# DLRM tower: eight 1000-row embedding lookups moved to one-hot matmuls on the TensorEngine, with the Gram spreading re-split across engines

A Trainium2 kernel in raw Bass, reviewed for correctness before it was run.

## The reference

~~~python
import numpy as np
import jax
import jax.numpy as jnp
def _softmax(x, axis=-1):
    return jax.nn.softmax(x, axis=axis)
def _gelu(x):
    return jax.nn.gelu(x, approximate=True)
def _silu(x):
    return jax.nn.silu(x)
def _sigmoid(x):
    return jax.nn.sigmoid(x)
def _layernorm(x, axis=-1, eps=1e-05):
    m = jnp.mean(x, axis=axis, keepdims=True)
    v = jnp.var(x, axis=axis, keepdims=True)
    return (x - m) / jnp.sqrt(v + eps)
def _scatter_add(tgt, idx, src, axis=0):
    return tgt.at[idx].add(src)
def _segment_sum(src, seg, n):
    return jax.ops.segment_sum(src, seg, n)
kernel_name = 'mk_dlrm_tower_d1_rec_r8_a22263'
def setup_inputs(seed: int=0):
    np.random.seed(seed)
    _w = jnp.asarray
    def _rec_inputs():
        import jax
        import jax.numpy as jnp
        _tk = jax.random.key(seed)
        ids = jnp.stack([jax.random.randint(jax.random.fold_in(_tk, 200 + f), (512,), 0, v, jnp.int32) for f, v in enumerate([1250, 1000, 1250, 125000, 12500, 1000, 12500, 12500, 1250, 1250, 1250, 1000, 12500, 1250, 12500, 1250, 1000, 1000, 1250, 12500, 12500, 12500, 1000, 1250, 1000, 1000])], axis=1)
        tbl_0 = 0.05 * jax.random.normal(jax.random.fold_in(_tk, 500 + 0), (1250, 128), jnp.float32)
        tbl_1 = 0.05 * jax.random.normal(jax.random.fold_in(_tk, 500 + 1), (1000, 128), jnp.float32)
        tbl_2 = 0.05 * jax.random.normal(jax.random.fold_in(_tk, 500 + 2), (1250, 128), jnp.float32)
        tbl_3 = 0.05 * jax.random.normal(jax.random.fold_in(_tk, 500 + 3), (125000, 128), jnp.float32)
        tbl_4 = 0.05 * jax.random.normal(jax.random.fold_in(_tk, 500 + 4), (12500, 128), jnp.float32)
        tbl_5 = 0.05 * jax.random.normal(jax.random.fold_in(_tk, 500 + 5), (1000, 128), jnp.float32)
        tbl_6 = 0.05 * jax.random.normal(jax.random.fold_in(_tk, 500 + 6), (12500, 128), jnp.float32)
        tbl_7 = 0.05 * jax.random.normal(jax.random.fold_in(_tk, 500 + 7), (12500, 128), jnp.float32)
        tbl_8 = 0.05 * jax.random.normal(jax.random.fold_in(_tk, 500 + 8), (1250, 128), jnp.float32)
        tbl_9 = 0.05 * jax.random.normal(jax.random.fold_in(_tk, 500 + 9), (1250, 128), jnp.float32)
        tbl_10 = 0.05 * jax.random.normal(jax.random.fold_in(_tk, 500 + 10), (1250, 128), jnp.float32)
        tbl_11 = 0.05 * jax.random.normal(jax.random.fold_in(_tk, 500 + 11), (1000, 128), jnp.float32)
        tbl_12 = 0.05 * jax.random.normal(jax.random.fold_in(_tk, 500 + 12), (12500, 128), jnp.float32)
        tbl_13 = 0.05 * jax.random.normal(jax.random.fold_in(_tk, 500 + 13), (1250, 128), jnp.float32)
        tbl_14 = 0.05 * jax.random.normal(jax.random.fold_in(_tk, 500 + 14), (12500, 128), jnp.float32)
        tbl_15 = 0.05 * jax.random.normal(jax.random.fold_in(_tk, 500 + 15), (1250, 128), jnp.float32)
        tbl_16 = 0.05 * jax.random.normal(jax.random.fold_in(_tk, 500 + 16), (1000, 128), jnp.float32)
        tbl_17 = 0.05 * jax.random.normal(jax.random.fold_in(_tk, 500 + 17), (1000, 128), jnp.float32)
        tbl_18 = 0.05 * jax.random.normal(jax.random.fold_in(_tk, 500 + 18), (1250, 128), jnp.float32)
        tbl_19 = 0.05 * jax.random.normal(jax.random.fold_in(_tk, 500 + 19), (12500, 128), jnp.float32)
        tbl_20 = 0.05 * jax.random.normal(jax.random.fold_in(_tk, 500 + 20), (12500, 128), jnp.float32)
        tbl_21 = 0.05 * jax.random.normal(jax.random.fold_in(_tk, 500 + 21), (12500, 128), jnp.float32)
        tbl_22 = 0.05 * jax.random.normal(jax.random.fold_in(_tk, 500 + 22), (1000, 128), jnp.float32)
        tbl_23 = 0.05 * jax.random.normal(jax.random.fold_in(_tk, 500 + 23), (1250, 128), jnp.float32)
        tbl_24 = 0.05 * jax.random.normal(jax.random.fold_in(_tk, 500 + 24), (1000, 128), jnp.float32)
        tbl_25 = 0.05 * jax.random.normal(jax.random.fold_in(_tk, 500 + 25), (1000, 128), jnp.float32)
        _rk = jax.random.fold_in(_tk, 7)
        r_dense_features = -0.000520686 + 1.00062 * jax.random.normal(jax.random.fold_in(_rk, 101), (512, 128), jnp.float32)
        W_top1 = 0.0405887 * jax.random.normal(jax.random.fold_in(_tk, 801), (607, 512), jnp.float32)
        W_top2 = 0.0441942 * jax.random.normal(jax.random.fold_in(_tk, 802), (512, 256), jnp.float32)
        W_top3 = 0.0625 * jax.random.normal(jax.random.fold_in(_tk, 803), (256, 1), jnp.float32)
        b_top1 = jnp.zeros((512,), jnp.float32)
        b_top2 = jnp.zeros((256,), jnp.float32)
        return (r_dense_features, ids, tbl_0, tbl_1, tbl_2, tbl_3, tbl_4, tbl_5, tbl_6, tbl_7, tbl_8, tbl_9, tbl_10, tbl_11, tbl_12, tbl_13, tbl_14, tbl_15, tbl_16, tbl_17, tbl_18, tbl_19, tbl_20, tbl_21, tbl_22, tbl_23, tbl_24, tbl_25, W_top1, b_top1, W_top2, b_top2, W_top3)
    r_dense_features, ids, tbl_0, tbl_1, tbl_2, tbl_3, tbl_4, tbl_5, tbl_6, tbl_7, tbl_8, tbl_9, tbl_10, tbl_11, tbl_12, tbl_13, tbl_14, tbl_15, tbl_16, tbl_17, tbl_18, tbl_19, tbl_20, tbl_21, tbl_22, tbl_23, tbl_24, tbl_25, W_top1, b_top1, W_top2, b_top2, W_top3 = _rec_inputs()
    def _L0_rec_setup():
        import jax, jax.numpy as jnp
        import numpy as np
        F = 26
        N = F + 1
        _TRIU_I, _TRIU_J = np.triu_indices(N, k=1)
        key = jax.random.key(seed)
        k1, k2 = jax.random.split(key)
        B, D = (2048, 128)
        dense_features = jax.random.normal(k1, (B, D), dtype=jnp.float32)
        sparse_features = jax.random.normal(k2, (B, F, D), dtype=jnp.float32)
        return {'dense_features': dense_features, 'sparse_features': sparse_features}
    _L0_rec_all = _L0_rec_setup()
    _L0_rec_in = {k: v for k, v in _L0_rec_all.items() if k in ()}
    del _L0_rec_all
    return {'r_dense_features': r_dense_features, 'ids': ids, 'tbl_0': tbl_0, 'tbl_1': tbl_1, 'tbl_2': tbl_2, 'tbl_3': tbl_3, 'tbl_4': tbl_4, 'tbl_5': tbl_5, 'tbl_6': tbl_6, 'tbl_7': tbl_7, 'tbl_8': tbl_8, 'tbl_9': tbl_9, 'tbl_10': tbl_10, 'tbl_11': tbl_11, 'tbl_12': tbl_12, 'tbl_13': tbl_13, 'tbl_14': tbl_14, 'tbl_15': tbl_15, 'tbl_16': tbl_16, 'tbl_17': tbl_17, 'tbl_18': tbl_18, 'tbl_19': tbl_19, 'tbl_20': tbl_20, 'tbl_21': tbl_21, 'tbl_22': tbl_22, 'tbl_23': tbl_23, 'tbl_24': tbl_24, 'tbl_25': tbl_25, 'W_top1': W_top1, 'b_top1': b_top1, 'W_top2': W_top2, 'b_top2': b_top2, 'W_top3': W_top3}
def reference(r_dense_features, ids, tbl_0, tbl_1, tbl_2, tbl_3, tbl_4, tbl_5, tbl_6, tbl_7, tbl_8, tbl_9, tbl_10, tbl_11, tbl_12, tbl_13, tbl_14, tbl_15, tbl_16, tbl_17, tbl_18, tbl_19, tbl_20, tbl_21, tbl_22, tbl_23, tbl_24, tbl_25, W_top1, b_top1, W_top2, b_top2, W_top3):
    import jax
    import jax.numpy as jnp
    def _L0_rec_ref(dense_features, sparse_features):
        import jax, jax.numpy as jnp
        import numpy as np
        F = 26
        N = F + 1
        _TRIU_I, _TRIU_J = np.triu_indices(N, k=1)
        combined = jnp.concatenate([dense_features[:, None, :], sparse_features], axis=1)
        interactions = jnp.einsum('bnd,bmd->bnm', combined, combined)
        interactions_flat = interactions[:, _TRIU_I, _TRIU_J]
        return jnp.concatenate([dense_features, interactions_flat], axis=1)
    e = jnp.stack([tbl_0[ids[:, 0]], tbl_1[ids[:, 1]], tbl_2[ids[:, 2]], tbl_3[ids[:, 3]], tbl_4[ids[:, 4]], tbl_5[ids[:, 5]], tbl_6[ids[:, 6]], tbl_7[ids[:, 7]], tbl_8[ids[:, 8]], tbl_9[ids[:, 9]], tbl_10[ids[:, 10]], tbl_11[ids[:, 11]], tbl_12[ids[:, 12]], tbl_13[ids[:, 13]], tbl_14[ids[:, 14]], tbl_15[ids[:, 15]], tbl_16[ids[:, 16]], tbl_17[ids[:, 17]], tbl_18[ids[:, 18]], tbl_19[ids[:, 19]], tbl_20[ids[:, 20]], tbl_21[ids[:, 21]], tbl_22[ids[:, 22]], tbl_23[ids[:, 23]], tbl_24[ids[:, 24]], tbl_25[ids[:, 25]]], axis=1)
    z = _L0_rec_ref(r_dense_features, e)
    z = z.reshape(z.shape[0], -1)
    h = jnp.concatenate([z, r_dense_features], axis=1)
    h = jnp.maximum(h @ W_top1 + b_top1, 0.0)
    h = jnp.maximum(h @ W_top2 + b_top2, 0.0)
    y = h @ W_top3
    return y
_drawn_inputs = setup_inputs
def setup_inputs(seed=0):
    import zlib
    import numpy as np
    out = dict(_drawn_inputs(seed))
    spreads = {'b_top1': (0.0, 0.1), 'b_top2': (0.0, 0.1)}
    factors = {}
    for name, (base, spread) in spreads.items():
        noise = np.random.default_rng([zlib.crc32(name.encode()), seed]).standard_normal(out[name].shape)
        drawn = base * np.exp(spread * noise) if base else spread * noise
        out[name] = jnp.asarray(drawn.astype(out[name].dtype))
    for name, factor in factors.items():
        out[name] = (out[name] * factor).astype(out[name].dtype)
    return out
~~~

## The kernel before

This version passed the check below.

~~~python
from contextlib import ExitStack
import concourse.bass as bass
from concourse import mybir
F32 = mybir.dt.float32
I32 = mybir.dt.int32
ALU = mybir.AluOpType
ACT = mybir.ActivationFunctionType
P = 128
Q = 32
NQ = P // Q
HALF = Q // 2
FIELDS = 26
N = FIELDS + 1
COLS = N - 1
RUN = -(-COLS // NQ)
GROUPS = [(0, 4), (4, 4), (8, 4), (12, 4), (16, 4), (20, 4), (24, 2), (26, 1)]
OPEN = 1
PER_ENGINE = len(GROUPS) // 2
def quadrant_columns(g):
    return min(RUN, COLS - RUN * g)
def pair_row(c, k):
    return c * N - c * (c + 1) // 2 + k - c - 1
def dlrm(nc, dense, ids, tables, w1, b1, w2, b2, w3, out):
    batch = dense.shape[0]
    tiles = batch // P
    pairs = tiles // 2
    n1, n2 = w1.shape[1], w2.shape[1]
    t1, t2 = n1 // P, n2 // P
    npair = N * (N - 1) // 2
    dense_v = dense.rearrange("(p t) d -> p t d", t=tiles)
    ids_v = ids.rearrange("(p t) f -> p t f", t=tiles)
    ctx = ExitStack()
    with ctx:
        def sb(name, shape, dt=F32):
            return ctx.enter_context(nc.sbuf_tensor(name, shape, dt))
        def bank(name):
            return ctx.enter_context(nc.psum_tensor(name, [P, 512], F32))
        def sem(name):
            return ctx.enter_context(nc.semaphore(name))
        ids_ring = sb("ids_ring", [P, 2, FIELDS], I32)
        rows = sb("rows", [P, 2, N, P])
        vecs = sb("vecs", [P, P, N])
        dense_t = sb("dense_t", [P, P])
        pair_dots = sb("pair_dots", [P, RUN, P])
        w_pair = sb("w_pair", [P, RUN, n1])
        w_dense = sb("w_dense", [P, n1])
        w_again = sb("w_again", [P, n1])
        w2_sb = sb("w2_sb", [P, t1, n2])
        w3_sb = sb("w3_sb", [P, t2])
        b1_sb = sb("b1_sb", [P, t1])
        b2_sb = sb("b2_sb", [P, t2])
        h1 = sb("h1", [P, t1, P])
        h2 = sb("h2", [P, t2, P])
        y_sb = sb("y_sb", [P, tiles])
        ident = sb("ident", [P, P])
        turned = [bank(f"turned{i}") for i in range(2)]
        gram = [bank(f"gram{i}") for i in range(2)]
        acc = [bank(f"acc{i}") for i in range(2)]
        ids_loaded = [sem(f"ids_loaded{s}") for s in range(2)]
        dense_loaded = [sem(f"dense_loaded{s}") for s in range(2)]
        gathered = [[sem(f"gathered{s}_{f}") for f in range(FIELDS)] for s in range(2)]
        weights_cleared = sem("weights_cleared")
        weights_loaded = sem("weights_loaded")
        again_loaded = sem("again_loaded")
        weights_summed = sem("weights_summed")
        tiles_begun = sem("tiles_begun")
        ident_cleared = sem("ident_cleared")
        ident_ready = sem("ident_ready")
        grams_cleared = sem("grams_cleared")
        transposed = [sem(f"transposed{s}") for s in range(2)]
        placed = [sem("placed_by_vector"), sem("placed_by_scalar")]
        gram_done = sem("gram_done")
        spread = [sem("spread_by_scalar"), sem("spread_by_vector")]
        layer1_done = sem("layer1_done")
        relu1 = [sem("relu1_by_scalar"), sem("relu1_by_vector")]
        layer2_done = sem("layer2_done")
        relu2 = [sem("relu2_by_scalar"), sem("relu2_by_vector")]
        layer3_done = sem("layer3_done")
        y_kept = sem("y_kept")
        stored = sem("stored")
        block = ctx.enter_context(nc.Block())
        @block.sync
        def _(sp):
            with sp.Fori(0, pairs) as i:
                for s in range(2):
                    sp.wait_ge(transposed[s], i * len(GROUPS) + OPEN)
                    t = i * 2 + s
                    sp.dma_start(ids_ring[:, s, :], ids_v[:, bass.ds(t, 1), :]).then_inc(ids_loaded[s], 16)
                    sp.dma_start(rows[:, s, 0, :], dense_v[:, bass.ds(t, 1), :]).then_inc(dense_loaded[s], 16)
            sp.wait_ge(y_kept, tiles + OPEN)
            sp.dma_start(out.rearrange("(p t) o -> p (t o)", t=tiles), y_sb[:, :]).then_inc(stored, 16)
            sp.wait_ge(stored, 16)
        @block.gpsimd
        def _(pool):
            pool.memset(ident[:, :], 0.0).then_inc(ident_cleared, 1)
            pool.wait_ge(ident_cleared, 1)
            pool.affine_select(out=ident[:, :], in_=ident[:, :], compare_op=ALU.not_equal, fill=1.0, base=0,
                               pattern=[[-1, P]], channel_multiplier=1).then_inc(ident_ready, 1)
            with pool.Fori(0, pairs) as i:
                for s in range(2):
                    pool.wait_ge(ids_loaded[s], i * 16 + 16)
                    pool.sem_inc(tiles_begun, 1)
                    for f in range(FIELDS):
                        pool.indirect_dma_start(
                            out=rows[:, s, f + 1, :], out_offset=None, in_=tables[f],
                            in_offset=bass.IndirectOffsetOnAxis(ap=ids_ring[:, s, f:f + 1], axis=0),
                        ).then_inc(gathered[s][f], 16)
        def place(eng, copy, e, i, s):
            for m in range(PER_ENGINE):
                first, many = GROUPS[2 * m + e]
                eng.wait_ge(transposed[s], i * len(GROUPS) + OPEN + 2 * m + e + 1)
                src = turned[e][:, 0:many * P].rearrange("d (n p) -> d n p", n=many)
                if first == 0:
                    copy(dense_t[:, :], src[:, 0, :])
                copy(vecs[:, :, first:first + many].rearrange("d p n -> d n p"), src).then_inc(placed[e], 1)
        def spread_half(eng, copy, h, t):
            eng.wait_ge(gram_done, t * 2 + h + 1)
            for q in range(NQ):
                for g in range(NQ):
                    w = quadrant_columns(g)
                    src = gram[h][Q * q:Q * q + Q, 0:HALF * COLS].rearrange("k (p c) -> k c p", c=COLS)
                    last = copy(pair_dots[Q * g:Q * g + Q, 0:w, Q * q + HALF * h:Q * q + HALF * h + HALF],
                                src[:, RUN * g:RUN * g + w, :])
            last.then_inc(spread[h], 1)
        @block.vector
        def _(dve):
            for opened in (placed[0], spread[1], y_kept):
                dve.sem_inc(opened, OPEN)
            dve.memset(w_pair[:, :, :], 0.0).then_inc(weights_cleared, 1)
            for h in range(2):
                dve.memset(gram[h][:, :], 0.0).then_inc(grams_cleared, 1)
            dve.wait_ge(again_loaded, 32)
            dve.tensor_tensor(w_dense[:, :], w_dense[:, :], w_again[:, :], ALU.add).then_inc(weights_summed, 1)
            with dve.Fori(0, pairs) as i:
                for s in range(2):
                    t = i * 2 + s
                    place(dve, dve.tensor_copy, 0, i, s)
                    spread_half(dve, dve.tensor_copy, 1, t)
                    dve.wait_ge(layer1_done, t * 2 + 2)
                    for b in range(t1 // 2):
                        last = dve.tensor_scalar(h1[:, t1 // 2 + b, :], acc[1][:, b * P:(b + 1) * P],
                                                 b1_sb[:, t1 // 2 + b:t1 // 2 + b + 1], 0.0, ALU.add, ALU.max)
                    last.then_inc(relu1[1], 1)
                    dve.wait_ge(layer2_done, t * 2 + 2)
                    dve.tensor_scalar(h2[:, 1, :], acc[1][:, 0:P], b2_sb[:, 1:2], 0.0, ALU.add,
                                      ALU.max).then_inc(relu2[1], 1)
                    dve.wait_ge(layer3_done, t + 1)
                    dve.tensor_copy(y_sb[:, bass.ds(t, 1)], acc[0][:, P:P + 1]).then_inc(y_kept, 1)
        @block.scalar
        def _(act):
            for opened in (placed[1], spread[0]):
                act.sem_inc(opened, OPEN)
            act.dma_start(w_dense[:, :], w1[0:P, :]).then_inc(again_loaded, 16)
            act.dma_start(w_again[:, :], w1[P + npair:P + npair + P, :]).then_inc(again_loaded, 16)
            act.dma_start(b1_sb[:, :], b1.rearrange("(u p) -> p u", p=P), allow_slow_non_contiguous=True).then_inc(weights_loaded, 16)
            act.dma_start(b2_sb[:, :], b2.rearrange("(u p) -> p u", p=P), allow_slow_non_contiguous=True).then_inc(weights_loaded, 16)
            act.dma_start(w3_sb[:, :], w3.rearrange("(u p) o -> p (u o)", p=P), allow_slow_non_contiguous=True).then_inc(weights_loaded, 16)
            act.dma_start(w2_sb[:, :, :], w2.rearrange("(u p) n -> p u n", p=P)).then_inc(weights_loaded, 16)
            act.wait_ge(weights_cleared, 1)
            for c in range(COLS):
                g, j = c // RUN, c % RUN
                r = P + pair_row(c, c + 1)
                act.dma_start(w_pair[Q * g + c + 1:Q * g + N, j, :],
                              w1[r:r + N - 1 - c, :]).then_inc(weights_loaded, 16)
            act.wait_ge(weights_loaded, (4 + COLS) * 16)
            def copy(dst, src):
                return act.activation(dst, src, ACT.Copy)
            with act.Fori(0, pairs) as i:
                for s in range(2):
                    t = i * 2 + s
                    place(act, copy, 1, i, s)
                    spread_half(act, copy, 0, t)
                    act.wait_ge(layer1_done, t * 2 + 1)
                    for b in range(t1 // 2):
                        last = act.activation(h1[:, b, :], acc[0][:, b * P:(b + 1) * P], ACT.Relu,
                                              bias=b1_sb[:, b:b + 1])
                    last.then_inc(relu1[0], 1)
                    act.wait_ge(layer2_done, t * 2 + 1)
                    act.activation(h2[:, 0, :], acc[0][:, 0:P], ACT.Relu,
                                   bias=b2_sb[:, 0:1]).then_inc(relu2[0], 1)
        @block.tensor
        def _(pe):
            for opened in transposed:
                pe.sem_inc(opened, OPEN)
            pe.wait_ge(ident_ready, 1)
            pe.wait_ge(grams_cleared, 2)
            def transposes(i, s, t):
                for n, (first, many) in enumerate(GROUPS):
                    pe.wait_ge(placed[n % 2], t * PER_ENGINE + OPEN + n // 2)
                    for v in range(first, first + many):
                        if v == 0:
                            pe.wait_ge(dense_loaded[s], i * 16 + 16)
                        else:
                            pe.wait_ge(gathered[s][v - 1], i * 16 + 16)
                        last = pe.transpose(turned[n % 2][:, (v - first) * P:(v - first + 1) * P],
                                            rows[:, s, v, :], ident[:, :])
                    last.then_inc(transposed[s], 1)
            def grams(t):
                for e in range(2):
                    pe.wait_ge(placed[e], t * PER_ENGINE + OPEN + PER_ENGINE)
                for h in range(2):
                    pe.wait_ge(spread[h], t + OPEN)
                    for m in range(HALF):
                        for q in range(NQ):
                            p = Q * q + HALF * h + m
                            last = pe.matmul(gram[h][Q * q:Q * q + N, m * COLS:(m + 1) * COLS],
                                             vecs[:, p, :], vecs[:, p, 0:COLS], start=True, stop=True)
                    last.then_inc(gram_done, 1)
            def layers(t):
                for h in range(2):
                    pe.wait_ge(spread[h], t + OPEN + 1)
                pe.wait_ge(y_kept, t + OPEN)
                for u in range(t1):
                    a, col = acc[u // (t1 // 2)], u % (t1 // 2) * P
                    units = slice(u * P, (u + 1) * P)
                    pe.matmul(a[:, col:col + P], w_dense[:, units], dense_t[:, :], start=True, stop=False)
                    for j in range(RUN):
                        k = Q * sum(j < quadrant_columns(g) for g in range(NQ))
                        last = pe.matmul(a[:, col:col + P], w_pair[0:k, j, units], pair_dots[0:k, j, :],
                                         start=False, stop=(j == RUN - 1))
                    if u % (t1 // 2) == t1 // 2 - 1:
                        last.then_inc(layer1_done, 1)
                for e in range(2):
                    pe.wait_ge(relu1[e], t + 1)
                for v in range(t2):
                    for u in range(t1):
                        last = pe.matmul(acc[v][:, 0:P], w2_sb[:, u, v * P:(v + 1) * P], h1[:, u, :],
                                         start=(u == 0), stop=(u == t1 - 1))
                    last.then_inc(layer2_done, 1)
                for e in range(2):
                    pe.wait_ge(relu2[e], t + 1)
                for v in range(t2):
                    last = pe.matmul(acc[0][:, P:P + 1], h2[:, v, :], w3_sb[:, v:v + 1],
                                     start=(v == 0), stop=(v == t2 - 1))
                last.then_inc(layer3_done, 1)
            with pe.Fori(0, pairs) as i:
                for s in range(2):
                    t = i * 2 + s
                    transposes(i, s, t)
                    grams(t)
                    if s == 0:
                        pe.wait_ge(weights_summed, 1)
                        pe.wait_ge(weights_loaded, (4 + COLS) * 16)
                    layers(t)
def kernel(**inputs):
    import numpy as _np
    import concourse.bacc as _bacc
    from concourse.bass_utils import run_bass_kernel_spmd as _run
    nc = _bacc.Bacc("TRN2", target_bir_lowering=False, num_devices=1)
    arrays, args = {}, {}
    for name in inputs:
        a = _np.ascontiguousarray(inputs[name])
        arrays[f"in_{name}_dram"] = a
        args[name] = nc.dram_tensor(f"in_{name}_dram", a.shape, mybir.dt.from_np(a.dtype),
                                    kind="ExternalInput").ap()
    batch = inputs["r_dense_features"].shape[0]
    out = nc.dram_tensor("out_dram", (batch, 1), F32, kind="ExternalOutput").ap()
    dlrm(nc, args["r_dense_features"], args["ids"], [args[f"tbl_{f}"] for f in range(FIELDS)],
         args["W_top1"], args["b_top1"], args["W_top2"], args["b_top2"], args["W_top3"], out)
    r = _run(nc, [arrays], core_ids=[0])
    return r.results[0]["out_dram"]
~~~

## The change

The eight 1000-row tables are no longer fetched by indirect DMA. Each is loaded whole as 125 partitions by 8 chunks and split into a float32r high part and remainder. One-hot matrices, built by comparing broadcast ids with row numbers, then select the rows, which stay in `found` already transposed. The remaining 18 fields are still gathered. Each Gram bank is now spread by both engines, two quadrants each, and the layers start their dense and first-half matmuls earlier, with layers 2 and 3 in two further PSUM banks.

~~~diff
--- before.py
+++ after.py
@@ -1,8 +1,10 @@
 from contextlib import ExitStack
 import concourse.bass as bass
 from concourse import mybir
 F32 = mybir.dt.float32
+F32R = mybir.dt.float32r
+F16 = mybir.dt.float16
 I32 = mybir.dt.int32
 ALU = mybir.AluOpType
 ACT = mybir.ActivationFunctionType
 P = 128
@@ -12,9 +14,13 @@
 FIELDS = 26
 N = FIELDS + 1
 COLS = N - 1
 RUN = -(-COLS // NQ)
-GROUPS = [(0, 4), (4, 4), (8, 4), (12, 4), (16, 4), (20, 4), (24, 2), (26, 1)]
+FOUND = [1, 5, 11, 16, 17, 22, 24, 25]
+CHUNKS = 8
+GROUPS = [(0, 2), (3, 3), (7, 4), (11, 1), (13, 4), (19, 2), (21, 2), (24, 1)]
+PICKED = [(0, 2, 2, 4), (2, 12, 1, 1), (3, 17, 2, 1), (5, 23, 1, 1), (6, 25, 2, 1)]
+GATHERED = [v - 1 for first, many in GROUPS for v in range(first, first + many) if v]
 OPEN = 1
 PER_ENGINE = len(GROUPS) // 2
 def quadrant_columns(g):
     return min(RUN, COLS - RUN * g)
@@ -52,14 +58,41 @@
         h1 = sb("h1", [P, t1, P])
         h2 = sb("h2", [P, t2, P])
         y_sb = sb("y_sb", [P, tiles])
         ident = sb("ident", [P, P])
+        ident16 = sb("ident16", [P, P], F16)
+        height = tables[FOUND[0]].shape[0] // CHUNKS
+        ids_all = sb("ids_all", [P, tiles, FIELDS], I32)
+        ids16 = sb("ids16", [P, tiles, len(FOUND)], F16)
+        row_int = sb("row_int", [P, CHUNKS], I32)
+        row = sb("row", [P, CHUNKS])
+        table = sb("table", [height, 2, CHUNKS * P])
+        high = sb("high", [height, 2, CHUNKS * P], F32R)
+        low = sb("low", [height, 2, CHUNKS * P], F32R)
+        wanted = sb("wanted", [P, 2, batch], F16)
+        onehot = sb("onehot", [height, 2, CHUNKS, batch], F32R)
+        found = sb("found", [P, len(FOUND), batch])
         turned = [bank(f"turned{i}") for i in range(2)]
         gram = [bank(f"gram{i}") for i in range(2)]
         acc = [bank(f"acc{i}") for i in range(2)]
+        top = [bank(f"top{i}") for i in range(2)]
+        spread_ids, picked_rows = acc, top
         ids_loaded = [sem(f"ids_loaded{s}") for s in range(2)]
         dense_loaded = [sem(f"dense_loaded{s}") for s in range(2)]
         gathered = [[sem(f"gathered{s}_{f}") for f in range(FIELDS)] for s in range(2)]
+        all_ids_loaded = sem("all_ids_loaded")
+        ids16_made = sem("ids16_made")
+        rows_numbered = sem("rows_numbered")
+        row_made = sem("row_made")
+        ident16_made = sem("ident16_made")
+        table_loaded = [sem(f"table_loaded{s}") for s in range(2)]
+        ids_spread = sem("ids_spread")
+        wanted_made = sem("wanted_made")
+        high_made = sem("high_made")
+        low_made = sem("low_made")
+        onehot_made = sem("onehot_made")
+        row_picked = sem("row_picked")
+        found_kept = sem("found_kept")
         weights_cleared = sem("weights_cleared")
         weights_loaded = sem("weights_loaded")
         again_loaded = sem("again_loaded")
         weights_summed = sem("weights_summed")
@@ -68,10 +101,11 @@
         ident_ready = sem("ident_ready")
         grams_cleared = sem("grams_cleared")
         transposed = [sem(f"transposed{s}") for s in range(2)]
         placed = [sem("placed_by_vector"), sem("placed_by_scalar")]
+        found_placed = sem("found_placed")
         gram_done = sem("gram_done")
-        spread = [sem("spread_by_scalar"), sem("spread_by_vector")]
+        spread = [sem("spread_by_vector"), sem("spread_by_scalar")]
         layer1_done = sem("layer1_done")
         relu1 = [sem("relu1_by_scalar"), sem("relu1_by_vector")]
         layer2_done = sem("layer2_done")
         relu2 = [sem("relu2_by_scalar"), sem("relu2_by_vector")]
@@ -80,9 +114,21 @@
         stored = sem("stored")
         block = ctx.enter_context(nc.Block())
         @block.sync
         def _(sp):
-            with sp.Fori(0, pairs) as i:
+            sp.dma_start(ids_all[:, :, :], ids.rearrange("(p t) f -> p t f", t=tiles)).then_inc(all_ids_loaded, 16)
+            def load_table(m):
+                if m >= 2:
+                    sp.wait_ge(low_made, m - 1)
+                sp.dma_start(table[:, m % 2, :], tables[FOUND[m]].rearrange("(p c) d -> p (c d)", c=CHUNKS)
+                             ).then_inc(table_loaded[m % 2], 16)
+            load_table(0)
+            for s in range(2):
+                sp.dma_start(ids_ring[:, s, :], ids_v[:, s, :]).then_inc(ids_loaded[s], 16)
+                sp.dma_start(rows[:, s, 0, :], dense_v[:, s, :]).then_inc(dense_loaded[s], 16)
+            for m in range(1, len(FOUND)):
+                load_table(m)
+            with sp.Fori(1, pairs) as i:
                 for s in range(2):
                     sp.wait_ge(transposed[s], i * len(GROUPS) + OPEN)
                     t = i * 2 + s
                     sp.dma_start(ids_ring[:, s, :], ids_v[:, bass.ds(t, 1), :]).then_inc(ids_loaded[s], 16)
@@ -95,13 +141,15 @@
             pool.memset(ident[:, :], 0.0).then_inc(ident_cleared, 1)
             pool.wait_ge(ident_cleared, 1)
             pool.affine_select(out=ident[:, :], in_=ident[:, :], compare_op=ALU.not_equal, fill=1.0, base=0,
                                pattern=[[-1, P]], channel_multiplier=1).then_inc(ident_ready, 1)
+            pool.iota(row_int[:, :], pattern=[[1, CHUNKS]], base=0,
+                      channel_multiplier=CHUNKS).then_inc(rows_numbered, 1)
             with pool.Fori(0, pairs) as i:
                 for s in range(2):
                     pool.wait_ge(ids_loaded[s], i * 16 + 16)
                     pool.sem_inc(tiles_begun, 1)
-                    for f in range(FIELDS):
+                    for f in GATHERED:
                         pool.indirect_dma_start(
                             out=rows[:, s, f + 1, :], out_offset=None, in_=tables[f],
                             in_offset=bass.IndirectOffsetOnAxis(ap=ids_ring[:, s, f:f + 1], axis=0),
                         ).then_inc(gathered[s][f], 16)
@@ -112,44 +160,64 @@
                 src = turned[e][:, 0:many * P].rearrange("d (n p) -> d n p", n=many)
                 if first == 0:
                     copy(dense_t[:, :], src[:, 0, :])
                 copy(vecs[:, :, first:first + many].rearrange("d p n -> d n p"), src).then_inc(placed[e], 1)
-        def spread_half(eng, copy, h, t):
-            eng.wait_ge(gram_done, t * 2 + h + 1)
-            for q in range(NQ):
-                for g in range(NQ):
-                    w = quadrant_columns(g)
+        def spread_columns(eng, copy, e, t):
+            for h in range(2):
+                eng.wait_ge(gram_done, t * 2 + OPEN + h + 1)
+                for q in (2 * e, 2 * e + 1):
                     src = gram[h][Q * q:Q * q + Q, 0:HALF * COLS].rearrange("k (p c) -> k c p", c=COLS)
-                    last = copy(pair_dots[Q * g:Q * g + Q, 0:w, Q * q + HALF * h:Q * q + HALF * h + HALF],
-                                src[:, RUN * g:RUN * g + w, :])
-            last.then_inc(spread[h], 1)
+                    for g in range(NQ):
+                        w = quadrant_columns(g)
+                        last = copy(pair_dots[Q * g:Q * g + Q, 0:w, Q * q + HALF * h:Q * q + HALF * h + HALF],
+                                    src[:, RUN * g:RUN * g + w, :])
+                last.then_inc(spread[e], 1)
         @block.vector
         def _(dve):
-            for opened in (placed[0], spread[1], y_kept):
+            for opened in (placed[0], spread[0], y_kept):
                 dve.sem_inc(opened, OPEN)
             dve.memset(w_pair[:, :, :], 0.0).then_inc(weights_cleared, 1)
             for h in range(2):
                 dve.memset(gram[h][:, :], 0.0).then_inc(grams_cleared, 1)
+            dve.wait_ge(ident_ready, 1)
+            dve.tensor_copy(ident16[:, :], ident[:, :]).then_inc(ident16_made, 1)
+            dve.wait_ge(rows_numbered, 1)
+            dve.tensor_copy(row[:, :], row_int[:, :]).then_inc(row_made, 1)
+            dve.wait_ge(all_ids_loaded, 16)
+            for m, f in enumerate(FOUND):
+                last = dve.tensor_copy(ids16[:, :, m], ids_all[:, :, f])
+            last.then_inc(ids16_made, 1)
+            dve.wait_ge(row_made, 1)
+            for m in range(len(FOUND)):
+                dve.wait_ge(high_made, m + 1)
+                if m >= 2:
+                    dve.wait_ge(row_picked, m - 1)
+                dve.tensor_tensor(low[:, m % 2, :], table[:, m % 2, :], high[:, m % 2, :],
+                                  ALU.subtract).then_inc(low_made, 1)
+                dve.wait_ge(wanted_made, m + 1)
+                for c in range(CHUNKS):
+                    dve.tensor_scalar(onehot[:, m % 2, c, :], wanted[0:height, m % 2, :], row[0:height, c:c + 1],
+                                      None, ALU.is_equal).then_inc(onehot_made, 1)
             dve.wait_ge(again_loaded, 32)
             dve.tensor_tensor(w_dense[:, :], w_dense[:, :], w_again[:, :], ALU.add).then_inc(weights_summed, 1)
             with dve.Fori(0, pairs) as i:
                 for s in range(2):
                     t = i * 2 + s
                     place(dve, dve.tensor_copy, 0, i, s)
-                    spread_half(dve, dve.tensor_copy, 1, t)
+                    spread_columns(dve, dve.tensor_copy, 0, t)
                     dve.wait_ge(layer1_done, t * 2 + 2)
                     for b in range(t1 // 2):
                         last = dve.tensor_scalar(h1[:, t1 // 2 + b, :], acc[1][:, b * P:(b + 1) * P],
                                                  b1_sb[:, t1 // 2 + b:t1 // 2 + b + 1], 0.0, ALU.add, ALU.max)
                     last.then_inc(relu1[1], 1)
                     dve.wait_ge(layer2_done, t * 2 + 2)
-                    dve.tensor_scalar(h2[:, 1, :], acc[1][:, 0:P], b2_sb[:, 1:2], 0.0, ALU.add,
+                    dve.tensor_scalar(h2[:, 1, :], top[1][:, 0:P], b2_sb[:, 1:2], 0.0, ALU.add,
                                       ALU.max).then_inc(relu2[1], 1)
                     dve.wait_ge(layer3_done, t + 1)
-                    dve.tensor_copy(y_sb[:, bass.ds(t, 1)], acc[0][:, P:P + 1]).then_inc(y_kept, 1)
+                    dve.tensor_copy(y_sb[:, bass.ds(t, 1)], top[0][:, P:P + 1]).then_inc(y_kept, 1)
         @block.scalar
         def _(act):
-            for opened in (placed[1], spread[0]):
+            for opened in (placed[1], spread[1]):
                 act.sem_inc(opened, OPEN)
             act.dma_start(w_dense[:, :], w1[0:P, :]).then_inc(again_loaded, 16)
             act.dma_start(w_again[:, :], w1[P + npair:P + npair + P, :]).then_inc(again_loaded, 16)
             act.dma_start(b1_sb[:, :], b1.rearrange("(u p) -> p u", p=P), allow_slow_non_contiguous=True).then_inc(weights_loaded, 16)
@@ -164,27 +232,70 @@
                               w1[r:r + N - 1 - c, :]).then_inc(weights_loaded, 16)
             act.wait_ge(weights_loaded, (4 + COLS) * 16)
             def copy(dst, src):
                 return act.activation(dst, src, ACT.Copy)
+            for m in range(len(FOUND) + 1):
+                if m < len(FOUND):
+                    act.wait_ge(ids_spread, m + 1)
+                    if m >= 2:
+                        act.wait_ge(onehot_made, (m - 1) * CHUNKS)
+                    copy(wanted[:, m % 2, :], spread_ids[m % 2][:, :]).then_inc(wanted_made, 1)
+                    act.wait_ge(table_loaded[m % 2], m // 2 * 16 + 16)
+                    if m >= 2:
+                        act.wait_ge(row_picked, m - 1)
+                    copy(high[:, m % 2, :], table[:, m % 2, :]).then_inc(high_made, 1)
+                if m >= 1:
+                    act.wait_ge(row_picked, m)
+                    copy(found[:, m - 1, :], picked_rows[(m - 1) % 2][:, :]).then_inc(found_kept, 1)
             with act.Fori(0, pairs) as i:
                 for s in range(2):
                     t = i * 2 + s
+                    act.wait_ge(gram_done, t * 2 + OPEN)
+                    for m, first, many, step in PICKED:
+                        last = copy(vecs[:, :, first:first + (many - 1) * step + 1:step].rearrange("d p n -> d n p"),
+                                    found[:, m:m + many, bass.ds(t * P, P)])
+                    last.then_inc(found_placed, 1)
                     place(act, copy, 1, i, s)
-                    spread_half(act, copy, 0, t)
+                    spread_columns(act, copy, 1, t)
                     act.wait_ge(layer1_done, t * 2 + 1)
                     for b in range(t1 // 2):
                         last = act.activation(h1[:, b, :], acc[0][:, b * P:(b + 1) * P], ACT.Relu,
                                               bias=b1_sb[:, b:b + 1])
                     last.then_inc(relu1[0], 1)
                     act.wait_ge(layer2_done, t * 2 + 1)
-                    act.activation(h2[:, 0, :], acc[0][:, 0:P], ACT.Relu,
+                    act.activation(h2[:, 0, :], top[0][:, 0:P], ACT.Relu,
                                    bias=b2_sb[:, 0:1]).then_inc(relu2[0], 1)
         @block.tensor
         def _(pe):
-            for opened in transposed:
+            for opened in (*transposed, gram_done):
                 pe.sem_inc(opened, OPEN)
             pe.wait_ge(ident_ready, 1)
             pe.wait_ge(grams_cleared, 2)
+            def spread_id(m):
+                if m >= 2:
+                    pe.wait_ge(wanted_made, m - 1)
+                for t in range(tiles):
+                    last = pe.matmul(spread_ids[m % 2][:, t * P:(t + 1) * P],
+                                     ids16[:, t, m:m + 1].to_broadcast([P, P]), ident16[:, :], start=True, stop=True)
+                last.then_inc(ids_spread, 1)
+            def pick(m):
+                pe.wait_ge(low_made, m + 1)
+                if m >= 2:
+                    pe.wait_ge(found_kept, m - 1)
+                for c in range(CHUNKS):
+                    pe.wait_ge(onehot_made, m * CHUNKS + c + 1)
+                    for n, part in enumerate((high, low)):
+                        last = pe.matmul(picked_rows[m % 2][:, :], part[:, m % 2, c * P:(c + 1) * P],
+                                         onehot[:, m % 2, c, :], start=(c == 0 and n == 0),
+                                         stop=(c == CHUNKS - 1 and n == 1))
+                last.then_inc(row_picked, 1)
+            pe.wait_ge(ident16_made, 1)
+            pe.wait_ge(ids16_made, 1)
+            spread_id(0)
+            for m in range(len(FOUND)):
+                if m + 1 < len(FOUND):
+                    spread_id(m + 1)
+                pick(m)
             def transposes(i, s, t):
                 for n, (first, many) in enumerate(GROUPS):
                     pe.wait_ge(placed[n % 2], t * PER_ENGINE + OPEN + n // 2)
                     for v in range(first, first + many):
@@ -197,41 +308,48 @@
                     last.then_inc(transposed[s], 1)
             def grams(t):
                 for e in range(2):
                     pe.wait_ge(placed[e], t * PER_ENGINE + OPEN + PER_ENGINE)
+                pe.wait_ge(found_placed, t + 1)
                 for h in range(2):
-                    pe.wait_ge(spread[h], t + OPEN)
+                    for e in range(2):
+                        pe.wait_ge(spread[e], t * 2 + OPEN + h)
                     for m in range(HALF):
                         for q in range(NQ):
                             p = Q * q + HALF * h + m
                             last = pe.matmul(gram[h][Q * q:Q * q + N, m * COLS:(m + 1) * COLS],
                                              vecs[:, p, :], vecs[:, p, 0:COLS], start=True, stop=True)
                     last.then_inc(gram_done, 1)
             def layers(t):
-                for h in range(2):
-                    pe.wait_ge(spread[h], t + OPEN + 1)
                 pe.wait_ge(y_kept, t + OPEN)
+                half = t1 // 2
                 for u in range(t1):
-                    a, col = acc[u // (t1 // 2)], u % (t1 // 2) * P
-                    units = slice(u * P, (u + 1) * P)
-                    pe.matmul(a[:, col:col + P], w_dense[:, units], dense_t[:, :], start=True, stop=False)
+                    pe.matmul(acc[u // half][:, u % half * P:(u % half + 1) * P], w_dense[:, u * P:(u + 1) * P],
+                              dense_t[:, :], start=(u % half == 0), stop=False, skip_group_check=True)
+                for e in range(2):
+                    pe.wait_ge(spread[e], t * 2 + OPEN + 2)
+                for u in range(t1):
                     for j in range(RUN):
                         k = Q * sum(j < quadrant_columns(g) for g in range(NQ))
-                        last = pe.matmul(a[:, col:col + P], w_pair[0:k, j, units], pair_dots[0:k, j, :],
-                                         start=False, stop=(j == RUN - 1))
-                    if u % (t1 // 2) == t1 // 2 - 1:
+                        last = pe.matmul(acc[u // half][:, u % half * P:(u % half + 1) * P],
+                                         w_pair[0:k, j, u * P:(u + 1) * P], pair_dots[0:k, j, :],
+                                         start=False, stop=(j == RUN - 1), skip_group_check=True)
+                    if u % half == half - 1:
                         last.then_inc(layer1_done, 1)
-                for e in range(2):
-                    pe.wait_ge(relu1[e], t + 1)
+                def layer2(v, blocks):
+                    for u in blocks:
+                        last = pe.matmul(top[v][:, 0:P], w2_sb[:, u, v * P:(v + 1) * P], h1[:, u, :],
+                                         start=(u == 0), stop=(u == t1 - 1))
+                    return last
+                pe.wait_ge(relu1[0], t + 1)
                 for v in range(t2):
-                    for u in range(t1):
-                        last = pe.matmul(acc[v][:, 0:P], w2_sb[:, u, v * P:(v + 1) * P], h1[:, u, :],
-                                         start=(u == 0), stop=(u == t1 - 1))
-                    last.then_inc(layer2_done, 1)
-                for e in range(2):
-                    pe.wait_ge(relu2[e], t + 1)
+                    layer2(v, range(half))
+                pe.wait_ge(relu1[1], t + 1)
                 for v in range(t2):
-                    last = pe.matmul(acc[0][:, P:P + 1], h2[:, v, :], w3_sb[:, v:v + 1],
+                    layer2(v, range(half, t1)).then_inc(layer2_done, 1)
+                for v in range(t2):
+                    pe.wait_ge(relu2[v], t + 1)
+                    last = pe.matmul(top[0][:, P:P + 1], h2[:, v, :], w3_sb[:, v:v + 1],
                                      start=(v == 0), stop=(v == t2 - 1))
                 last.then_inc(layer3_done, 1)
             with pe.Fori(0, pairs) as i:
                 for s in range(2):
~~~

## The check

The check is the build for the chip, then a run in the instruction-level simulator with its race detector on. The run must end, and the outputs must be finite and agree with the reference within bounds. The ways it can end:

A. it passes
B. a data race: two accesses to the same memory (SBUF, PSUM or DRAM) that nothing orders, a PSUM bank conflict among them
C. a semaphore race: a wait that different increments can meet, or an increment or clear that is not ordered with a wait and can change what the wait sees
D. deadlock or hang: instructions wait on each other for ever, whether the build finds the cycle, the simulator stops, or the run times out
E. NaN or inf turns up in an output or on the way
F. wrong values: finite, but they differ from the reference by more than the check allows
G. a read of memory that was never written or still holds another tile's data, or an access out of bounds
H. the build refuses the kernel: no space, an operand or instruction that the hardware rules do not allow, or a check of the builder such as low-precision accumulation
I. the chip stops the program with an error

## The review, before the run

**Indices and layout, safe.** The vectors in `GROUPS` are 0,1,3–5,7–11,13–16,19–22,24. `PICKED` adds 2,6,12,17,18,23,25,26, so all 27 columns of `vecs` are written. `FOUND` names exactly the 1000-row tables, so `height` is 125. The view `(p c) d` puts row 8p+c where the iota also gives 8p+c. Column t·128+p of `spread_ids` is the id of batch row p·tiles+t, which matches the `(p t)` view.

**Space, safe.** Eight PSUM tensors of one bank each fill PSUM exactly. SBUF comes to about 149 KB per partition. There are about 95 semaphores.

**Numerics, safe.** Ids below 1000 are exact in fp16. High plus low restores nearly all fp32 bits, and both matmul operands are float32r tensors.

**Prologue rings, safe.**
- `table`: reload m waits `low_made >= m-1`. The subtraction follows `high_made`, so both readers are done.
- `high`, `low` and `onehot`: rewritten after `row_picked >= m-1`.
- `wanted`: rewritten after `(m - 1) * CHUNKS` one-hots.
- `acc` as `spread_ids`: rewritten after `wanted_made >= m-1`. Its last read precedes layer 1 through `onehot_made` 64.
- `top` as `picked_rows`: rewritten after `found_kept >= m-1`.
- Tracing m=0..8 on PE, ACT and DVE shows no cycle.

**Main-loop counts, safe.** `transposed[s]` is 1+8 after the first pair, and SP at i=1 waits for 9. `gram_done` opens at 1 and gains 2 per tile, so ACT's wait for 3 at t=1 covers both reads of the old `vecs`. In `grams`, h=1 waits for `spread` 2t+2, which is the h=0 spread of the same tile. That is stricter than needed, but PE has already posted the `gram_done` it depends on, so there is no hang.

**PSUM groups, safe.** In `layers` only the first matmul of each `acc` bank has `start`. The second column block finds its bits clear and overwrites. This is the first-matmul-only idiom of the Trainium skill's "PSUM — Partial Sum Buffer". Layer 2 and layer 3 write `top` after `relu2` and `y_kept`.

**PSUM bank sharing, some risk.** DVE and ACT now read the same `gram[h]` at once, but `for q in (2 * e, 2 * e + 1)` keeps them in different quadrants. That is legal by the bank × quadrant rule and fails only if the check works per bank.

**Least trusted: `found` on ScalarE.** ACT writes it with `copy(found[:, m - 1, :], picked_rows[(m - 1) % 2][:, :]).then_inc(found_kept, 1)`. ACT reads it back in the loop with `found[:, m:m + many, bass.ds(t * P, P)]`. The only wait between the end of the prologue and that read is `act.wait_ge(gram_done, t * 2 + OPEN)`. At t=0 that asks for 1, which PE posts at the very start with `pe.sem_inc`.

ACT never waits on `found_kept`. The indirect path covers part of it: ACT's last `row_picked >= 8` follows `pick(7)`, which waited for `found_kept >= 6`. That orders slots 0–5 only. Slots 6 and 7 are written in the last two prologue trips, and `(6, 25, 2, 1)` reads them at t=0 with no wait in between that covers them.

Program order on one engine does not make a read after a write safe. The Trainium skill's "VectorE: DVE Perf Modes" measures stale reads in this situation, including a ScalarE accumulator output consumed by the next operation. On silicon the four copies in between would probably hide it, but a happens-before detector would not count them.

The code treats the same situation as unsafe elsewhere: `pool.wait_ge(ident_cleared, 1)` before `affine_select`, and `dve.wait_ge(row_made, 1)` before `row` is used. ACT lacks the matching wait for `found_kept` 8. Later tiles are covered through `found_placed` and `gram_done`.

**Builder.** `skip_group_check`, the stride-0 stationary and the stepped slice of `vecs` are new here, and each looks legal.

Chances: A 0.30, B 0.56, C 0.02, D 0.02, E 0.01, F 0.02, G 0.01, H 0.05, I 0.01

Forecast: B

## The result

The version failed with a data race.

~~~text
RaceCondition: Single-core race (core 0)
READ(found) without proper synchronization with prior op WRITE(found) which is Activation instruction #55, but this READ is only synchronized with Activation instructions through #54.
Prior Instruction I-542 : ACT Activation wait:S[row_picked]>=7 out=[dt.float32@found_set+3072:[[4096, 128], [1, 512]]] in=[dt.float32@top0_set:[[512, 128], [1, 512]], 0, 1, 0] func=ActivationFunctionType.Copy  update:S[found_kept]++1
Current Instruction I-591 : ACT Activation out=[dt.float32@vecs_set+25:[[3456, 128], [1, 2], [27, 128]]] in=[dt.float32@found_set:R[Activation_tmp_589][[4096, 128], [512, 2], [1, 128]], 0, 1, 0] func=ActivationFunctionType.Copy  update:S[found_placed]++1
~~~

## The repair

A later version passed the same check. Against the failing version:

~~~diff
--- before.py
+++ after.py
@@ -246,6 +246,7 @@
                 if m >= 1:
                     act.wait_ge(row_picked, m)
                     copy(found[:, m - 1, :], picked_rows[(m - 1) % 2][:, :]).then_inc(found_kept, 1)
+            act.wait_ge(found_kept, len(FOUND))
             with act.Fori(0, pairs) as i:
                 for s in range(2):
                     t = i * 2 + s
~~~

## Why

The fault lies in how ScalarE hands `found` to itself. The prologue writes it with `copy(found[:, m - 1, :], picked_rows[(m - 1) % 2][:, :]).then_inc(found_kept, 1)`. The main loop reads it with `found[:, m:m + many, bass.ds(t * P, P)]`.

Between the end of the prologue and that read, the only wait is `act.wait_ge(gram_done, t * 2 + OPEN)`. At t=0 it asks for 1, and PE posts that before any work through `for opened in (*transposed, gram_done):` and `pe.sem_inc(opened, OPEN)`. It therefore orders nothing.

**The write.** I-542 writes at `found_set+3072`. A slot is 512 elements, so this is slot 6. Its wait `row_picked>=7` matches the prologue trip m=7.

**The read.** I-591 writes `vecs_set+25` with two columns and raises `found_placed`. That is the `PICKED` entry `(6, 25, 2, 1)`, which reads slots 6 and 7. It must be t=0. At t=1 the wait is for `gram_done` 3, which PE posts only after `pe.wait_ge(found_placed, t + 1)` for tile 0, so the writes are ordered by then.

**The numbers 55 and 54.** The scalar block first starts 6 + 26 = 32 DMAs. Trip m=0 then issues two copies, and trips 1 to 7 issue three each. If DMA starts and copies are counted but waits and increments are not, the copy into `high` in trip 7 is 32 + 22 = 54. The copy into slot 6 is 55, and slot 7 is 56. The tool does not state its numbering, but both of its numbers fit.

Ordering through 54 follows from the code. In trip 8, ACT waits for `row_picked` 8. PE raises that at the end of `pick(7)`, which waited for `low_made` 8. DVE raises that after `high_made` 8, the increment of copy 54. `pick(7)` also waited for `found_kept` 6, which covers slots 0 to 5 only. Copies 55 and 56 raise only `found_kept`. The value 6 is the largest that anything waits for, since PE's `pe.wait_ge(found_kept, m - 1)` peaks at m=7.

The first four `PICKED` copies read slots 0 to 5 and are covered. The fifth is the first to touch slots 6 and 7. The tool names slot 6. Slot 7 lacks an ordering by the same argument, though the message does not report it.

**The repair.** The whole repair is `act.wait_ge(found_kept, len(FOUND))` before the loop. `found_kept` is raised only by the eight copies into `found`, once each, so 8 means that all have completed. It adds no cycle, because all eight increments belong to instructions that ACT issued earlier. One wait is enough, because `found` is never written again.

This is a real ordering of write before read and not a way of silencing the check. The changed spreading, the Gram banks, the layers and the one-hot rings are untouched, and the repaired version passed with them. The evidence does not settle whether the values read would have been wrong, since the run stopped at the race.

## On a chip

Harm is possible but not shown: the Trainium skill's "VectorE: DVE Perf Modes" measures stale same-engine reads when the operations are consecutive with no semaphore, a ScalarE accumulator output used as the next operation's scale among them. It also says that one intervening VectorE operation removed the staleness. Here four ScalarE copies lie between the slot 7 write and its read, so a stale read seems unlikely, but nothing shown measures this case.

## The review in hindsight

The review was right in both letter and place. The deciding step was to put a number on each indirect order: "That orders slots 0–5 only", set against the `PICKED` entry that reads slots 6 and 7 at t=0. It also saw that the `gram_done` wait is met by the opening increment and so guards nothing on the first tile.

A weaker review could have stopped at strict program order on ScalarE, or at the chain through `row_picked`, which covers most of the buffer. This one separated the covered slots from the uncovered ones and predicted the reading instruction that the tool named.

The other suspicion, two engines reading one Gram bank in different quadrants, was kept as a smaller risk. The repaired version passed with that code unchanged.

## What to carry to other kernels

When an engine reads back what it wrote itself, look for a wait or an explicit drain that covers that write, directly or through another engine, because program order on one engine does not make a read after a write safe. In a prologue with a ring of two, back-pressure waits from another engine can order all but the last writes, so count the largest value that anything waits for against the total number of increments. A wait that is met by an opening increment posted before any work orders nothing on the first trip.
